# Re-timing of the feed-forward GEMMs, maxima evacuation, attention-output copy and final combine across the slots of the hand-synchronised pipeline

A Trainium2 kernel in raw Bass, reviewed for correctness before it was run.

## The reference

~~~python
import numpy as np
import jax
import jax.numpy as jnp
def _softmax(x, axis=-1):
    return jax.nn.softmax(x, axis=axis)
def _gelu(x):
    return jax.nn.gelu(x, approximate=True)
def _silu(x):
    return jax.nn.silu(x)
def _sigmoid(x):
    return jax.nn.sigmoid(x)
def _layernorm(x, axis=-1, eps=1e-05):
    m = jnp.mean(x, axis=axis, keepdims=True)
    v = jnp.var(x, axis=axis, keepdims=True)
    return (x - m) / jnp.sqrt(v + eps)
def _scatter_add(tgt, idx, src, axis=0):
    return tgt.at[idx].add(src)
def _segment_sum(src, seg, n):
    return jax.ops.segment_sum(src, seg, n)
kernel_name = 'mk_xattn_ffn_d1_seqx_r8_6cfca1'
def setup_inputs(seed: int=0):
    np.random.seed(seed)
    _w = jnp.asarray
    def _rec_inputs():
        import jax
        import jax.numpy as jnp
        _rk = jax.random.key(seed)
        x = 7.22e-05 + 1 * jax.random.normal(jax.random.fold_in(_rk, 1), (16, 128, 256), jnp.float32)
        _lenS = 128 - jax.random.randint(jax.random.fold_in(_rk, 7), (16,), 0, max(1, 128 // 4) + 1, jnp.int32)
        _lenS2 = 128 - jax.random.randint(jax.random.fold_in(_rk, 8), (16,), 0, max(1, 128 // 4) + 1, jnp.int32)
        _ctx_2048P = jax.random.normal(jax.random.fold_in(_rk, 11), (16, 16, 256), jnp.float32)
        _ctx_2048c = jax.random.dirichlet(jax.random.fold_in(_rk, 511), 0.3 * jnp.ones((16,), jnp.float32), (16, 128))
        _ctx_2048t = jnp.einsum('bsk,bkd->bsd', _ctx_2048c, _ctx_2048P)
        _ctx_2048t = _ctx_2048t * jax.lax.rsqrt(jnp.mean(jnp.square(_ctx_2048t)) + 1e-12) * 0.953939
        ctx_2048 = 4.13588e-05 + 0.999923 * (_ctx_2048t + 0.3 * jax.random.normal(jax.random.fold_in(_rk, 611), (16, 128, 256), jnp.float32))
        return (x, ctx_2048)
    x, ctx_2048 = _rec_inputs()
    def _L0_xattn_setup():
        import jax, jax.numpy as jnp
        import numpy as np
        N_HEAD = 8
        key = jax.random.key(seed)
        k1, k2, k3 = jax.random.split(key, 3)
        B, D, L = (4, 128, 256)
        q = jax.random.normal(k1, (B, D, L), dtype=jnp.float32)
        k = jax.random.normal(k2, (B, D, L), dtype=jnp.float32)
        v = jax.random.normal(k3, (B, D, L), dtype=jnp.float32)
        gamma = jnp.ones((), dtype=jnp.float32)
        return {'q': q, 'k': k, 'v': v, 'gamma': gamma}
    _L0_xattn_all = _L0_xattn_setup()
    _L0_xattn_in = {k: v for k, v in _L0_xattn_all.items() if k in ('gamma',)}
    del _L0_xattn_all
    def _L0_ffn_setup():
        import jax, jax.numpy as jnp
        import numpy as np
        H = 256
        key = jax.random.key(seed)
        ks = jax.random.split(key, 10)
        s = 1.0 / np.sqrt(H)
        x = jax.random.normal(ks[0], (4, 256, H), dtype=jnp.float32)
        Wg = jax.random.uniform(ks[1], (2, H), jnp.float32, -s, s)
        W0a = jax.random.uniform(ks[2], (2 * H, H), jnp.float32, -s, s)
        b0a = jax.random.uniform(ks[3], (2 * H,), jnp.float32, -s, s)
        W0b = jax.random.uniform(ks[4], (H, 2 * H), jnp.float32, -s, s)
        b0b = jax.random.uniform(ks[5], (H,), jnp.float32, -s, s)
        W1a = jax.random.uniform(ks[6], (2 * H, H), jnp.float32, -s, s)
        b1a = jax.random.uniform(ks[7], (2 * H,), jnp.float32, -s, s)
        W1b = jax.random.uniform(ks[8], (H, 2 * H), jnp.float32, -s, s)
        b1b = jax.random.uniform(ks[9], (H,), jnp.float32, -s, s)
        return {'x': x, 'Wg': Wg, 'W0a': W0a, 'b0a': b0a, 'W0b': W0b, 'b0b': b0b, 'W1a': W1a, 'b1a': b1a, 'W1b': W1b, 'b1b': b1b}
    _L0_ffn_all = _L0_ffn_setup()
    _L0_ffn_in = {k: v for k, v in _L0_ffn_all.items() if k in ('Wg', 'W0a', 'b0a', 'W0b', 'b0b', 'W1a', 'b1a', 'W1b', 'b1b')}
    del _L0_ffn_all
    return {'x': x, 'ctx_2048': ctx_2048, 'L0_xattn_gamma': _L0_xattn_in['gamma'], 'L0_ffn_Wg': _L0_ffn_in['Wg'], 'L0_ffn_W0a': _L0_ffn_in['W0a'], 'L0_ffn_b0a': _L0_ffn_in['b0a'], 'L0_ffn_W0b': _L0_ffn_in['W0b'], 'L0_ffn_b0b': _L0_ffn_in['b0b'], 'L0_ffn_W1a': _L0_ffn_in['W1a'], 'L0_ffn_b1a': _L0_ffn_in['b1a'], 'L0_ffn_W1b': _L0_ffn_in['W1b'], 'L0_ffn_b1b': _L0_ffn_in['b1b']}
def reference(x, ctx_2048, L0_xattn_gamma, L0_ffn_Wg, L0_ffn_W0a, L0_ffn_b0a, L0_ffn_W0b, L0_ffn_b0b, L0_ffn_W1a, L0_ffn_b1a, L0_ffn_W1b, L0_ffn_b1b):
    import jax
    import jax.numpy as jnp
    def _L0_xattn_ref(q, k, v, gamma):
        import jax, jax.numpy as jnp
        import numpy as np
        N_HEAD = 8
        B, Dq, Lq = q.shape
        Dv, Lk = (v.shape[-2], v.shape[-1])
        h = N_HEAD
        dq = Dq // h
        dv = Dv // h
        qh = q.reshape(B, h, dq, Lq)
        kh = k.reshape(B, h, dq, Lk)
        vh = v.reshape(B, h, dv, Lk)
        scale = 1.0 / jnp.sqrt(jnp.asarray(dq, dtype=q.dtype))
        qk = jnp.einsum('bhdq,bhdl->bhql', qh, kh) * scale
        sm = jax.nn.softmax(qk, axis=-1)
        ret = jnp.einsum('bhql,bhdl->bhdq', sm, vh)
        ret = ret.reshape(B, Dv, Lq)
        return gamma * ret
    def _L0_ffn_ref(x, Wg, W0a, b0a, W0b, b0b, W1a, b1a, W1b, b1b):
        import jax, jax.numpy as jnp
        import numpy as np
        H = 256
        scores = jax.nn.softmax(jnp.einsum('bsh,eh->bse', x, Wg), axis=-1)
        top_expert = jnp.argmax(scores, axis=-1)
        h0 = jax.nn.gelu(jnp.einsum('bsh,fh->bsf', x, W0a) + b0a, approximate=False)
        out0 = jnp.einsum('bsf,hf->bsh', h0, W0b) + b0b
        h1 = jax.nn.relu(jnp.einsum('bsh,fh->bsf', x, W1a) + b1a)
        out1 = jnp.einsum('bsf,hf->bsh', h1, W1b) + b1b
        mask0 = (top_expert == 0).astype(x.dtype)[..., None]
        return out0 * mask0 + out1 * (1.0 - mask0)
    x = x + _L0_xattn_ref(_layernorm(x, axis=-1), ctx_2048, ctx_2048, L0_xattn_gamma)
    x = x + _L0_ffn_ref(_layernorm(x, axis=-1), L0_ffn_Wg, L0_ffn_W0a, L0_ffn_b0a, L0_ffn_W0b, L0_ffn_b0b, L0_ffn_W1a, L0_ffn_b1a, L0_ffn_W1b, L0_ffn_b1b)
    return x
_drawn_inputs = setup_inputs
def setup_inputs(seed=0):
    import zlib
    import numpy as np
    out = dict(_drawn_inputs(seed))
    spreads = {}
    factors = {'L0_ffn_b0a': 6.217, 'L0_ffn_b0b': 2.916, 'L0_ffn_b1a': 5.067, 'L0_ffn_b1b': 2.784}
    for name, (base, spread) in spreads.items():
        noise = np.random.default_rng([zlib.crc32(name.encode()), seed]).standard_normal(out[name].shape)
        drawn = base * np.exp(spread * noise) if base else spread * noise
        out[name] = jnp.asarray(drawn.astype(out[name].dtype))
    for name, factor in factors.items():
        out[name] = (out[name] * factor).astype(out[name].dtype)
    return out
~~~

## The kernel before

This version passed the check below.

~~~python
from contextlib import ExitStack
import concourse.bass as bass
from concourse import mybir
F32 = mybir.dt.float32
F32R = mybir.dt.float32r
BF16 = mybir.dt.bfloat16
ACT = mybir.ActivationFunctionType
ALU = mybir.AluOpType
AX = mybir.AxisListType
B, C, L = 16, 128, 256
HEADS = 8
DH = C // HEADS
LC = L // 128
EXPERTS = 2
HID = 2 * L
HM = HID // 128
UNITS = EXPERTS * HM
EPS = 1e-5
SCALE = float(DH) ** -0.5
PAIRS = HEADS // 2
SLOTS = B * PAIRS
Q_PART = (1, 1, 0)
K_PART = (2, 3, 2)
STACK = DH * len(Q_PART)
ROWS = STACK + 2
STACK_INC = 2 * len(Q_PART) * 16
LEAD = 7
AHEAD = 4
EARLY = {2: -5, 3: -2}
QK = 3
XV = 4
X1 = 8
def build(nc, qkin, xvin, w1, w2, b1, b2, wg, gamma, out):
    with ExitStack() as stack:
        def sb(name, shape, dt=F32):
            return stack.enter_context(nc.sbuf_tensor(name, shape, dt))
        def pb(name, shape, dt=F32):
            return stack.enter_context(nc.psum_tensor(name, shape, dt))
        def sem(name):
            return stack.enter_context(nc.semaphore(name))
        qk = sb("qk", [128, QK, 2, L])
        parts = sb("parts", [128, 2, 4, L], F32R)
        qkst = sb("qkst", [128, 4, PAIRS, 2, L], F32R)
        xv = sb("xv", [128, XV, 2, L])
        vt = sb("vt", [128, 2, LC * HEADS, 32])
        w1t = sb("w1t", [128, LC, EXPERTS, HID])
        w2t = sb("w2t", [128, UNITS, L])
        b1t = sb("b1t", [128, UNITS])
        wgb = sb("wgb", [128, EXPERTS, L])
        wgd = sb("wgd", [128, L])
        gam = sb("gam", [128, 1])
        identf = sb("identf", [128, 128])
        onesb = sb("onesb", [128, 128], BF16)
        power = sb("power", [128, 1])
        bias_f = sb("bias_f", [128, EXPERTS * L])
        bias_r = sb("bias_r", [128, EXPERTS * L])
        bias_p = sb("bias_p", [128, 3, EXPERTS * L], BF16)
        bias_rows = sb("bias_rows", [128, EXPERTS * L], BF16)
        mv1 = sb("mv1", [128, 2, 16])
        mv2 = sb("mv2", [128, 2, 16])
        nmax = sb("nmax", [128, 2, LC, 2, PAIRS])
        mhigh = sb("mhigh", [HEADS, 2, L], F32R)
        mlow = sb("mlow", [HEADS, 2, L], F32R)
        P = sb("P", [128, 2, PAIRS, 2, LC, L])
        ods = sb("ods", [128, 2, L])
        rden = sb("rden", [128, LC * HEADS])
        attT = sb("attT", [128, LC, C])
        x1 = sb("x1", [128, X1, L])
        xn = sb("xn", [128, 2, L])
        gate_prod = sb("gate_prod", [128, L])
        lead = sb("lead", [128, X1])
        mask = sb("mask", [128, X1, EXPERTS])
        xnT = sb("xnT", [128, 2, LC, 2 * C])
        hid = sb("hid", [128, UNITS, 2 * C])
        yt = sb("yt", [128, 2, L])
        y = sb("y", [128, 2, L])
        smax = pb("smax", [128, 2, LC, L])
        st = pb("st", [128, 2, LC, L])
        od = pb("od", [128, 2 * L])
        ff = [pb(f"ff{n}", [128, 2, 2 * C]) for n in range(2)]
        tr = pb("tr", [128, 2, LC, 128])
        s_qk = [sem(f"s_qk{n}") for n in range(QK)]
        s_xv = [sem(f"s_xv{n}") for n in range(XV)]
        s_w1, s_w2, s_small = sem("s_w1"), sem("s_w2"), sem("s_small")
        s_stk = [sem(f"s_stk{n}") for n in range(4)]
        s_mst = [sem(f"s_mst{n}") for n in range(4)]
        s_st = [sem(f"s_st{n}") for n in range(2)]
        s_const, s_ones, s_kones, s_kones_p, s_bias, s_wgd, s_vones = map(
            sem, ("s_const", "s_ones", "s_kones", "s_kones_p", "s_bias", "s_wgd", "s_vones"))
        s_stat1, s_aggr1, s_var1, s_rstd1, s_qn = map(sem, ("s_stat1", "s_aggr1", "s_var1", "s_rstd1", "s_qn"))
        s_hi, s_lo, s_k0hi, s_k0lo = map(sem, ("s_hi", "s_lo", "s_k0hi", "s_k0lo"))
        s_smax, s_max, s_mT, s_mhi, s_mrow = map(sem, ("s_smax", "s_max", "s_mT", "s_mhi", "s_mrow"))
        s_sc, s_exp, s_vt, s_pv = map(sem, ("s_sc", "s_exp", "s_vt", "s_pv"))
        s_ods, s_odT, s_rden, s_attT, s_aT, s_x1 = map(
            sem, ("s_ods", "s_odT", "s_rden", "s_attT", "s_aT", "s_x1"))
        s_stat2, s_aggr2, s_var2, s_rstd2, s_xn = map(sem, ("s_stat2", "s_aggr2", "s_var2", "s_rstd2", "s_xn"))
        s_lead, s_mask = sem("s_lead"), sem("s_mask")
        s_xT, s_xTc = sem("s_xT"), sem("s_xTc")
        s_g1, s_hid, s_g2 = sem("s_g1"), sem("s_hid"), sem("s_g2")
        s_y0, s_y = sem("s_y0"), sem("s_y")
        block = stack.enter_context(nc.Block())
        def prepared(n):
            return [c for c in range(2, B) if EARLY.get(c, PAIRS * (c - AHEAD) + 2) == n]
        def stack_copy(eng, c, e, r):
            qp, kp = Q_PART[r], K_PART[r]
            eng.dma_start(qkst[64 * e + DH * r:64 * e + DH * (r + 1), c % 4, :, :, :].bitcast(F32),
                          parts[64 * e:64 * e + 64, c % 2, qp:kp + 1:kp - qp, :].bitcast(F32)
                          ).then_inc(s_stk[c % 4], 16)
        @block.sync
        def _(sp):
            def load_qk(c):
                if c >= QK:
                    sp.wait_ge(s_lo, c - QK + 1)
                sp.dma_start(qk[:, c % QK, :, :].rearrange("p n l -> p (n l)"), qkin[c]).then_inc(s_qk[c % QK], 16)
            def load_xv(c):
                if c >= XV:
                    sp.wait_ge(s_x1, c - XV + 1)
                sp.dma_start(xv[:, c % XV, :, :].rearrange("p n l -> p (n l)"), xvin[c]).then_inc(s_xv[c % XV], 16)
            def stacks(c):
                if c >= 4:
                    sp.wait_ge(s_sc, PAIRS * (c - 3))
                for r in range(3):
                    sp.wait_ge((s_hi, s_lo, s_lo)[r], c + 1)
                    for e in range(2):
                        stack_copy(sp, c, e, r)
            def max_rows(c):
                for n, part in enumerate((mhigh, mlow)):
                    sp.wait_ge((s_mhi, s_mrow)[n], c + 1)
                    sp.dma_start(qkst[STACK + n:STACK + n + 65:64, c % 4, :, 0, :].bitcast(F32),
                                 part[:, c % 2, :].bitcast(F32)).then_inc(s_mst[c % 4], 16)
            def store(b):
                sp.wait_ge(s_y, b + 1)
                sp.dma_start(out[b], y[:, b % 2, :]).then_inc(s_st[b % 2], 16)
            load_qk(0)
            load_qk(1)
            sp.wait_ge(s_kones, 1)
            sp.wait_ge(s_kones_p, 1)
            sp.wait_ge(s_hi, 1)
            sp.wait_ge(s_k0hi, 1)
            stack_copy(sp, 0, 0, 0)
            sp.wait_ge(s_k0lo, 1)
            stack_copy(sp, 0, 0, 1)
            sp.wait_ge(s_lo, 1)
            stack_copy(sp, 0, 0, 2)
            load_qk(2)
            stacks(1)
            sp.dma_start(wgb[:, :, :].rearrange("p a c -> p (a c)"), wg.partition_broadcast(128)).then_inc(s_small, 16)
            sp.dma_start(bias_f[:, :], b2.partition_broadcast(128)).then_inc(s_small, 16)
            sp.dma_start(gam[:, :], gamma.partition_broadcast(128)).then_inc(s_small, 16)
            sp.dma_start(b1t[:, :], b1).then_inc(s_small, 16)
            max_rows(0)
            load_xv(0)
            load_qk(3)
            stacks(2)
            load_xv(1)
            load_qk(4)
            sp.dma_start(w1t[:, :, :, :].rearrange("p a e f -> p (a e f)"), w1).then_inc(s_w1, 16)
            sp.dma_start(w2t[:, :, :].rearrange("p u l -> p (u l)"), w2).then_inc(s_w2, 16)
            load_xv(2)
            max_rows(1)
            stacks(3)
            load_qk(5)
            for b in range(B):
                if 1 <= b and b + 1 < B:
                    max_rows(b + 1)
                if b + 3 < B:
                    load_xv(b + 3)
                if b + 4 < B:
                    stacks(b + 4)
                if b + 6 < B:
                    load_qk(b + 6)
                if b >= 5:
                    store(b - 5)
            for b in range(B - 5, B):
                store(b)
            for n in range(2):
                sp.wait_ge(s_st[n], 16 * (B // 2))
        @block.gpsimd
        def _(pool):
            def rstd(b, mv, s_var, s_rstd):
                pool.wait_ge(s_var, b + 1)
                pool.tensor_tensor(mv[:, b % 2, 11:12], mv[:, b % 2, 10:11], power[:, :], ALU.pow).then_inc(s_rstd, 1)
            def low(c):
                pool.wait_ge(s_hi, c + 1)
                pool.tensor_tensor(parts[:, c % 2, 0:4:3, :], qk[:, c % QK, :, :], parts[:, c % 2, 1:3, :],
                                   ALU.subtract).then_inc(s_lo, 1)
            def pad_values(b):
                pool.wait_ge(s_xv[b % XV], 16 * (b // XV + 1))
                if b >= 2:
                    pool.wait_ge(s_pv, b - 1)
                pool.tensor_copy(vt[:, b % 2, :, 0:DH], xv[:, b % XV, 1, :].rearrange("p (h d) -> p h d", d=DH)).then_inc(s_vt, 1)
            def masks(b):
                pool.wait_ge(s_lead, b + 1)
                for e, op in enumerate((ALU.is_ge, ALU.is_lt)):
                    pool.tensor_scalar(mask[:, b % X1, e:e + 1], lead[:, b % X1:b % X1 + 1], 0.0, None,
                                       op).then_inc(s_mask, 1)
            pool.memset(power[:, :], -0.5).then_inc(s_const, 1)
            pool.wait_ge(s_const, 1)
            pool.memset(qkst[96:128, :, :, 1, :].rearrange("p s j l -> p (s j) l").bitcast(F32), 1.0).then_inc(s_kones_p, 1)
            pool.wait_ge(s_kones_p, 1)
            pool.wait_ge(s_k0hi, 1)
            pool.tensor_tensor(parts[:, 0, 3, :], qk[:, 0, 1, :], parts[:, 0, 2, :], ALU.subtract).then_inc(s_k0lo, 1)
            rstd(0, mv1, s_var1, s_rstd1)
            rstd(1, mv1, s_var1, s_rstd1)
            pool.memset(identf[:, :], 0.0).then_inc(s_const, 1)
            pool.wait_ge(s_const, 2)
            pool.affine_select(out=identf[:, :], in_=identf[:, :], compare_op=ALU.not_equal, fill=1.0,
                               base=0, pattern=[[-1, 128]], channel_multiplier=1).then_inc(s_const, 1)
            low(1)
            pool.memset(vt[:, :, :, DH:].rearrange("p s h d -> p (s h) d"), 0.0).then_inc(s_vones, 1)
            pool.wait_ge(s_vones, 1)
            pool.memset(vt[:, :, :, DH:DH + 1].rearrange("p s h d -> p (s h) d"), 1.0).then_inc(s_vones, 1)
            pool.wait_ge(s_vones, 2)
            for n in range(-LEAD, SLOTS):
                b, j = divmod(n, PAIRS)
                for c in prepared(n):
                    rstd(c, mv1, s_var1, s_rstd1)
                    low(c)
                if n == -1:
                    pad_values(0)
                if b < 0:
                    continue
                if j == 2 and b + 1 < B:
                    pad_values(b + 1)
                if j == 0 and b >= 2:
                    rstd(b - 2, mv2, s_var2, s_rstd2)
                if j == 2 and b >= 2:
                    masks(b - 2)
            rstd(B - 2, mv2, s_var2, s_rstd2)
            masks(B - 2)
            rstd(B - 1, mv2, s_var2, s_rstd2)
            masks(B - 1)
        @block.vector
        def _(dve):
            def moments(b, src, mv, s_stat, s_aggr, s_var):
                m = mv[:, b % 2, :]
                dve.bn_stats(m[:, 0:6], src).then_inc(s_stat, 1)
                dve.wait_ge(s_stat, b + 1)
                dve.bn_aggr(m[:, 8:10], m[:, 0:6]).then_inc(s_aggr, 1)
                dve.wait_ge(s_aggr, b + 1)
                dve.tensor_scalar_add(m[:, 10:11], m[:, 9:10], EPS).then_inc(s_var, 1)
            def moments1(c):
                dve.wait_ge(s_qk[c % QK], 16 * (c // QK + 1))
                moments(c, qk[:, c % QK, 0, :], mv1, s_stat1, s_aggr1, s_var1)
            def q_norm(c):
                m = mv1[:, c % 2, :]
                dve.wait_ge(s_rstd1, c + 1)
                dve.tensor_scalar(qk[:, c % QK, 0, :], qk[:, c % QK, 0, :], m[:, 8:9], m[:, 11:12],
                                  ALU.subtract, ALU.mult).then_inc(s_qn, 1)
            def take_max(c, j):
                dve.wait_ge(s_smax, PAIRS * c + j + 1)
                if j == 0 and c >= 2:
                    dve.wait_ge(s_mT, c - 1)
                dve.tensor_reduce(nmax[:, c % 2, :, :, j].rearrange("p a e -> p e a"), smax[:, :, :, :], AX.X, ALU.max,
                                  negate=True).then_inc(s_max, 1)
            def max_parts(c):
                dve.wait_ge(s_mhi, c + 1)
                if c >= 2:
                    dve.wait_ge(s_mst[(c - 2) % 4], 32 * ((c - 2) // 4 + 1))
                dve.tensor_tensor(mlow[:, c % 2, :], tr[0:HEADS, 1, :, :].rearrange("p a t -> p (a t)"),
                                  mhigh[:, c % 2, :], ALU.subtract).then_inc(s_mrow, 1)
            def normalise(b):
                dve.wait_ge(s_odT, b + 1)
                by_head = od[:, :].rearrange("p (n d) -> p n d", d=32)
                dve.reciprocal(rden[:, :], by_head[:, :, DH]).then_inc(s_rden, 1)
                dve.wait_ge(s_rden, b + 1)
                dve.tensor_tensor(attT[:, :, :].rearrange("p a (h d) -> p (a h) d", d=DH), by_head[:, :, 0:DH],
                                  rden[:, :].unsqueeze(2).to_broadcast([128, LC * HEADS, DH]),
                                  ALU.mult).then_inc(s_attT, 1)
            def residual(b):
                dve.wait_ge(s_aT, b + 1)
                if b == 0:
                    dve.wait_ge(s_small, 64)
                dve.wait_ge(s_xv[b % XV], 16 * (b // XV + 1))
                if b >= X1:
                    dve.wait_ge(s_y, b - X1 + 1)
                dve.scalar_tensor_tensor(out=x1[:, b % X1, :], in0=od[:, 0:L], scalar=gam[:, 0:1], in1=xv[:, b % XV, 0, :],
                                         op0=ALU.mult, op1=ALU.add).then_inc(s_x1, 1)
            def moments2(b):
                dve.wait_ge(s_x1, b + 1)
                moments(b, x1[:, b % X1, :], mv2, s_stat2, s_aggr2, s_var2)
            def x_norm(b):
                m = mv2[:, b % 2, :]
                dve.wait_ge(s_rstd2, b + 1)
                if b >= 2:
                    dve.wait_ge(s_xT, b - 1)
                dve.tensor_scalar(xn[:, b % 2, :], x1[:, b % X1, :], m[:, 8:9], m[:, 11:12],
                                  ALU.subtract, ALU.mult).then_inc(s_xn, 1)
            def gate(b):
                dve.wait_ge(s_xn, b + 1)
                if b == 0:
                    dve.wait_ge(s_wgd, 1)
                dve.tensor_tensor_reduce(out=gate_prod[:, :], in0=xn[:, b % 2, :], in1=wgd[:, :], scale=1.0,
                                         scalar=0.0, op0=ALU.mult, op1=ALU.add,
                                         accum_out=lead[:, b % X1:b % X1 + 1]).then_inc(s_lead, 1)
            def final(b):
                t = b % 2
                dve.wait_ge(s_g2, b + 1)
                dve.wait_ge(s_mask, 2 * (b + 1))
                dve.scalar_tensor_tensor(out=yt[:, t, :], in0=ff[t][:, 0, :], scalar=mask[:, b % X1, 0:1],
                                         in1=x1[:, b % X1, :], op0=ALU.mult, op1=ALU.add).then_inc(s_y0, 1)
                dve.wait_ge(s_y0, b + 1)
                if b >= 2:
                    dve.wait_ge(s_st[t], 16 * (b // 2))
                dve.scalar_tensor_tensor(out=y[:, t, :], in0=ff[t][:, 1, :], scalar=mask[:, b % X1, 1:2],
                                         in1=yt[:, t, :], op0=ALU.mult, op1=ALU.add).then_inc(s_y, 1)
            def gate_and_bias():
                dve.memset(onesb[:, :], 1.0).then_inc(s_ones, 1)
                dve.memset(bias_rows[:, :], 0.0).then_inc(s_ones, 1)
                dve.wait_ge(s_small, 64)
                dve.tensor_tensor(wgd[:, :], wgb[:, 0, :], wgb[:, 1, :], ALU.subtract).then_inc(s_wgd, 1)
                dve.tensor_copy(bias_p[:, 0, :], bias_f[:, :]).then_inc(s_bias, 1)
                dve.wait_ge(s_bias, 1)
                dve.tensor_tensor(bias_r[:, :], bias_f[:, :], bias_p[:, 0, :], ALU.subtract).then_inc(s_bias, 1)
                dve.wait_ge(s_bias, 2)
                dve.tensor_copy(bias_p[:, 1, :], bias_r[:, :]).then_inc(s_bias, 1)
                dve.wait_ge(s_bias, 3)
                dve.tensor_tensor(bias_p[:, 2, :], bias_r[:, :], bias_p[:, 1, :], ALU.subtract).then_inc(s_bias, 1)
                dve.wait_ge(s_bias, 4)
                dve.wait_ge(s_ones, 2)
                for n in range(3):
                    dve.tensor_copy(bias_rows[32 * n:32 * n + 1, :], bias_p[32 * n:32 * n + 1, n, :]).then_inc(s_bias, 1)
            dve.memset(qkst[32:64, :, :, 1, :].rearrange("p s j l -> p (s j) l").bitcast(F32), 1.0).then_inc(s_kones, 1)
            moments1(0)
            q_norm(0)
            dve.wait_ge(s_qn, 1)
            dve.tensor_copy(parts[:, 0, 1, :], qk[:, 0, 0, :]).then_inc(s_hi, 1)
            dve.wait_ge(s_hi, 1)
            dve.tensor_tensor(parts[:, 0, 0, :], qk[:, 0, 0, :], parts[:, 0, 1, :], ALU.subtract).then_inc(s_lo, 1)
            moments1(1)
            q_norm(1)
            for n in range(-LEAD, SLOTS):
                b, j = divmod(n, PAIRS)
                c, k = divmod(n + LEAD, PAIRS)
                if c < B:
                    take_max(c, k)
                for p in prepared(n):
                    moments1(p)
                for p in prepared(n - 1):
                    q_norm(p)
                if k == 0 and 1 <= c <= B:
                    max_parts(c - 1)
                if n == -1:
                    gate_and_bias()
                if j == 0 and b >= 2:
                    residual(b - 2)
                    moments2(b - 2)
                    if b >= 6 and b % 2 == 0:
                        final(b - 5)
                if j == 1 and b >= 2:
                    x_norm(b - 2)
                    gate(b - 2)
                if j == 3 and b >= 1:
                    normalise(b - 1)
                    if b >= 5 and b % 2:
                        final(b - 5)
            residual(B - 2)
            moments2(B - 2)
            final(B - 5)
            x_norm(B - 2)
            gate(B - 2)
            normalise(B - 1)
            residual(B - 1)
            moments2(B - 1)
            x_norm(B - 1)
            gate(B - 1)
            for b in range(B - 4, B):
                final(b)
        @block.scalar
        def _(act):
            def high(c):
                act.wait_ge(s_qn, c + 1)
                if c >= 2:
                    act.wait_ge(s_stk[(c - 2) % 4], STACK_INC * ((c - 2) // 4 + 1))
                act.activation(parts[:, c % 2, 1:3, :], qk[:, c % QK, :, :], ACT.Copy).then_inc(s_hi, 1)
            def exp(b, j):
                if j == 0 and b >= 2:
                    act.wait_ge(s_pv, b - 1)
                act.wait_ge(s_sc, PAIRS * b + j + 1)
                act.activation(P[:, b % 2, j, :, :, :].rearrange("p e a l -> p (e a l)"),
                               st[:, :, :, :].rearrange("p e a l -> p (e a l)"), ACT.Exp,
                               scale=SCALE).then_inc(s_exp, 1)
            def copy_max(c):
                if c >= 2:
                    act.wait_ge(s_mst[(c - 2) % 4], 32 * ((c - 2) // 4 + 1))
                act.wait_ge(s_mT, c + 1)
                act.activation(mhigh[:, c % 2, :], tr[0:HEADS, 1, :, :].rearrange("p a t -> p (a t)"),
                               ACT.Copy).then_inc(s_mhi, 1)
            def copy_od(b):
                act.wait_ge(s_pv, b + 1)
                act.activation(ods[:, :, :].rearrange("p g l -> p (g l)"), od[:, :], ACT.Copy).then_inc(s_ods, 1)
            def copy_xT(b):
                act.wait_ge(s_xT, b + 1)
                act.activation(xnT[:, b // 2 % 2, :, b % 2 * C:(b % 2 + 1) * C], tr[:, 0, :, :],
                               ACT.Copy).then_inc(s_xTc, 1)
            def hidden(i, u):
                if u % 2 == 0:
                    act.wait_ge(s_g1, UNITS // 2 * i + u // 2 + 1)
                if u == 0 and i:
                    act.wait_ge(s_g2, 2 * i)
                act.activation(hid[:, u, :], ff[u // 2 % 2][:, u % 2, :],
                               ACT.Gelu if u < HM else ACT.Relu, bias=b1t[:, u:u + 1]).then_inc(s_hid, 1)
            act.wait_ge(s_qk[0], 16)
            act.activation(parts[:, 0, 2, :], qk[:, 0, 1, :], ACT.Copy).then_inc(s_k0hi, 1)
            act.wait_ge(s_kones, 1)
            act.wait_ge(s_kones_p, 1)
            act.wait_ge(s_hi, 1)
            act.wait_ge(s_k0hi, 1)
            stack_copy(act, 0, 1, 0)
            act.wait_ge(s_k0lo, 1)
            stack_copy(act, 0, 1, 1)
            act.wait_ge(s_lo, 1)
            stack_copy(act, 0, 1, 2)
            high(1)
            for n in range(-LEAD, SLOTS):
                b, j = divmod(n, PAIRS)
                c, k = divmod(n + LEAD, PAIRS)
                if b >= 0:
                    exp(b, j)
                if k == 0 and 1 <= c <= B:
                    copy_max(c - 1)
                for p in prepared(n - 2):
                    high(p)
                if j == 0 and b >= 5 and b % 2:
                    for u in range(6, 8):
                        hidden((b - 5) // 2, u)
                if j == 1 and b >= 1:
                    if b >= 4 and b % 2 == 0:
                        if b == 4:
                            act.wait_ge(s_small, 64)
                        for u in range(4):
                            hidden((b - 4) // 2, u)
                    copy_od(b - 1)
                if j == 3 and b >= 2:
                    copy_xT(b - 2)
                    if b >= 4 and b % 2 == 0:
                        for u in range(4, 6):
                            hidden((b - 4) // 2, u)
            for u in range(4):
                hidden(B // 2 - 2, u)
            copy_od(B - 1)
            copy_xT(B - 2)
            for u in range(4, 8):
                hidden(B // 2 - 2, u)
            copy_xT(B - 1)
            for u in range(UNITS):
                hidden(B // 2 - 1, u)
        @block.tensor
        def _(pe):
            def maxima(c, j):
                s = c % 4
                if j == 0:
                    pe.wait_ge(s_stk[s], STACK_INC * (c // 4 + 1))
                if c or j:
                    pe.wait_ge(s_max, PAIRS * c + j)
                for a in range(LC):
                    for e in range(2):
                        rows = slice(64 * e, 64 * e + STACK)
                        mm = pe.matmul(smax[:, e, a, :], qkst[rows, s, j, 0, a * 128:(a + 1) * 128],
                                       qkst[rows, s, j, 1, :], start=True, stop=True)
                mm.then_inc(s_smax, 1)
            def scores(b, j):
                s = b % 4
                if j == 0:
                    pe.wait_ge(s_mst[s], 32 * (b // 4 + 1))
                if b or j:
                    pe.wait_ge(s_exp, PAIRS * b + j)
                for a in range(LC):
                    for e in range(2):
                        rows = slice(64 * e, 64 * e + ROWS)
                        mm = pe.matmul(st[:, e, a, :], qkst[rows, s, j, 1, a * 128:(a + 1) * 128],
                                       qkst[rows, s, j, 0, :], start=True, stop=True)
                mm.then_inc(s_sc, 1)
            def values(b):
                pe.wait_ge(s_exp, PAIRS * (b + 1))
                pe.wait_ge(s_vt, b + 1)
                if b:
                    pe.wait_ge(s_x1, b)
                for e in range(2):
                    for a in range(LC):
                        for j in range(PAIRS):
                            mm = pe.matmul(od[32 * j:32 * j + 32, e * L:(e + 1) * L], vt[:, b % 2, HEADS * a + PAIRS * e + j, :],
                                           P[:, b % 2, j, e, a, :], start=a == 0, stop=a == LC - 1)
                mm.then_inc(s_pv, 1)
            def transpose_od(b):
                pe.wait_ge(s_ods, b + 1)
                for a in range(LC):
                    for e in range(2):
                        mm = pe.transpose(od[:, (2 * a + e) * 128:(2 * a + e + 1) * 128],
                                          ods[:, e, a * 128:(a + 1) * 128], identf[:, :])
                mm.then_inc(s_odT, 1)
            def transpose_att(b):
                pe.wait_ge(s_attT, b + 1)
                for a in range(LC):
                    mm = pe.transpose(od[:, a * 128:(a + 1) * 128], attT[:, a, :], identf[:, :])
                mm.then_inc(s_aT, 1)
            def transpose_max(c, after):
                pe.wait_ge(s_max, PAIRS * (c + 1))
                if after:
                    pe.wait_ge(s_xTc, after)
                if c:
                    pe.wait_ge(s_mrow, c)
                for a in range(LC):
                    mm = pe.transpose(tr[0:HEADS, 1, a, :], nmax[:, c % 2, a, :, :].rearrange("p e j -> p (e j)"),
                                      identf[:, :])
                mm.then_inc(s_mT, 1)
            def transpose_x(b, after):
                pe.wait_ge(s_xn, b + 1)
                if b:
                    pe.wait_ge(s_xTc, b)
                pe.wait_ge(s_mrow, after)
                for a in range(LC):
                    mm = pe.transpose(tr[:, 0, a, :], xn[:, b % 2, a * 128:(a + 1) * 128], identf[:, :])
                mm.then_inc(s_xT, 1)
            def gemm1(i, u):
                e, m = divmod(u, HM)
                if u == 0:
                    pe.wait_ge(s_xTc, 2 * i + 2)
                    if i == 0:
                        pe.wait_ge(s_w1, 16)
                if u in (0, 2) and i:
                    pe.wait_ge(s_y, 2 * i - 1 + u // 2)
                if u >= 4 and u % 2 == 0:
                    pe.wait_ge(s_hid, UNITS * i + u - 2)
                for a in range(LC):
                    mm = pe.matmul(ff[u // 2 % 2][:, u % 2, :], w1t[:, a, e, m * 128:(m + 1) * 128],
                                   xnT[:, i % 2, a, :], start=a == 0, stop=a == LC - 1)
                if u % 2:
                    mm.then_inc(s_g1, 1)
            def gemm2(b, units):
                t = b % 2
                if 0 in units:
                    if b == 0:
                        pe.wait_ge(s_w2, 16)
                        pe.wait_ge(s_bias, 7)
                        pe.wait_ge(s_ones, 2)
                    pe.wait_ge(s_hid, UNITS * (b // 2) + (UNITS if t else UNITS - 2))
                    pe.matmul(ff[t][:, :, :], onesb[:, :], bias_rows[:, :], start=True, stop=False)
                for u in units:
                    if u == UNITS - 2 and t == 0:
                        pe.wait_ge(s_hid, UNITS * (b // 2 + 1))
                    mm = pe.matmul(ff[t][:, u // HM, :], hid[:, u, t * C:(t + 1) * C],
                                   w2t[:, u, :], start=False, stop=u == UNITS - 1)
                if UNITS - 1 in units:
                    mm.then_inc(s_g2, 1)
            for n in range(-LEAD, SLOTS):
                b, j = divmod(n, PAIRS)
                c, k = divmod(n + LEAD, PAIRS)
                if b >= 0:
                    scores(b, j)
                if c < B:
                    maxima(c, k)
                if k == 0 and 1 <= c <= B:
                    if c == 1:
                        pe.wait_ge(s_const, 3)
                    transpose_max(c - 1, max(0, b - 2))
                even = b >= 4 and b % 2 == 0
                odd = b >= 5 and b % 2
                if j == 0:
                    if b >= 2:
                        transpose_att(b - 2)
                    if even:
                        for u in range(0, 4):
                            gemm1((b - 4) // 2, u)
                    if odd:
                        gemm2(b - 5, range(0, 5))
                if j == 1 and b >= 1:
                    if b == 1:
                        pe.wait_ge(s_vones, 2)
                    values(b - 1)
                if j == 2:
                    if b >= 2:
                        transpose_x(b - 2, min(b + 2, B))
                    if even:
                        for u in range(4, 6):
                            gemm1((b - 4) // 2, u)
                    if odd:
                        gemm2(b - 5, range(5, 8))
                        gemm2(b - 4, range(0, 2))
                if j == 3 and b >= 1:
                    transpose_od(b - 1)
                    if even:
                        for u in range(6, 8):
                            gemm1((b - 4) // 2, u)
                    if odd:
                        gemm2(b - 4, range(2, 8))
            transpose_att(B - 2)
            for u in range(0, 4):
                gemm1(B // 2 - 2, u)
            values(B - 1)
            transpose_x(B - 2, B)
            transpose_od(B - 1)
            for u in range(4, 8):
                gemm1(B // 2 - 2, u)
            transpose_att(B - 1)
            gemm2(B - 4, range(0, 8))
            gemm2(B - 3, range(0, 4))
            transpose_x(B - 1, B)
            gemm2(B - 3, range(4, 8))
            for u in range(UNITS):
                gemm1(B // 2 - 1, u)
            for b in range(B - 2, B):
                gemm2(b, range(0, 8))
def kernel(x, ctx_2048, L0_xattn_gamma, L0_ffn_Wg, L0_ffn_W0a, L0_ffn_b0a, L0_ffn_W0b, L0_ffn_b0b,
           L0_ffn_W1a, L0_ffn_b1a, L0_ffn_W1b, L0_ffn_b1b):
    import concourse.bacc as bacc
    import numpy as np
    from concourse.bass_utils import run_bass_kernel_spmd
    f = np.ascontiguousarray
    ctx = np.asarray(ctx_2048)
    x = np.asarray(x)
    qk = np.stack([x, ctx], axis=2).reshape(B, 2, PAIRS, DH, 2, L).transpose(0, 1, 3, 2, 4, 5)
    v = ctx.reshape(B, HEADS, DH, LC, 128).transpose(0, 4, 3, 1, 2).reshape(B, 128, L)
    xv = np.stack([x, v], axis=2)
    w1 = np.stack([np.asarray(L0_ffn_W0a), np.asarray(L0_ffn_W1a)])
    w1 = w1.reshape(EXPERTS, HID, LC, 128).transpose(3, 2, 0, 1)
    w2 = np.stack([np.asarray(L0_ffn_W0b), np.asarray(L0_ffn_W1b)])
    w2 = w2.reshape(EXPERTS, L, HM, 128).transpose(3, 0, 2, 1)
    b1 = np.stack([np.asarray(L0_ffn_b0a), np.asarray(L0_ffn_b1a)]).reshape(UNITS, 128).T
    b2 = np.stack([np.asarray(L0_ffn_b0b), np.asarray(L0_ffn_b1b)])
    arrays = {
        "qk": f(qk.reshape(B, 128, -1)), "xv": f(xv.reshape(B, 128, -1)),
        "w1": f(w1.reshape(128, -1)), "w2": f(w2.reshape(128, -1)), "b1": f(b1),
        "b2": f(b2.reshape(-1)), "wg": f(np.asarray(L0_ffn_Wg).reshape(-1)),
        "gamma": f(np.asarray(L0_xattn_gamma).reshape(1)),
    }
    nc = bacc.Bacc("TRN2", target_bir_lowering=False, num_devices=1)
    args = [nc.dram_tensor(f"in_{n}", a.shape, F32, kind="ExternalInput").ap() for n, a in arrays.items()]
    out = nc.dram_tensor("out", (B, C, L), F32, kind="ExternalOutput").ap()
    build(nc, *args, out)
    r = run_bass_kernel_spmd(nc, [{f"in_{n}": a for n, a in arrays.items()}], core_ids=[0])
    return r.results[0]["out"]
~~~

## The change

The change spreads the feed-forward work more evenly over the four slots of each batch, so that PE, ACT and DVE wait less on each other. From batch 4 on, both halves of GEMM1 and all its activations fall in the even batch, and GEMM2 runs in blocks of four units. `copy_max` and `max_parts` move one slot later, `copy_od` moves to slot 2, and `final` runs earlier on DVE to free the `ff` banks sooner. Arithmetic, buffers and semaphores stay the same; only the program order of each engine changes.

~~~diff
--- before.py
+++ after.py
@@ -337,24 +337,24 @@
                 for p in prepared(n):
                     moments1(p)
                 for p in prepared(n - 1):
                     q_norm(p)
-                if k == 0 and 1 <= c <= B:
+                if (k == 0 and b < 4 or k == 1 and b >= 4) and 1 <= c <= B:
                     max_parts(c - 1)
                 if n == -1:
                     gate_and_bias()
                 if j == 0 and b >= 2:
+                    if b >= 6 and b % 2 == 0:
+                        final(b - 5)
                     residual(b - 2)
                     moments2(b - 2)
-                    if b >= 6 and b % 2 == 0:
-                        final(b - 5)
                 if j == 1 and b >= 2:
                     x_norm(b - 2)
                     gate(b - 2)
                 if j == 3 and b >= 1:
                     normalise(b - 1)
-                    if b >= 5 and b % 2:
-                        final(b - 5)
+                if j == 1 and b >= 5 and b % 2:
+                    final(b - 5)
             residual(B - 2)
             moments2(B - 2)
             final(B - 5)
             x_norm(B - 2)
@@ -416,27 +416,27 @@
                 b, j = divmod(n, PAIRS)
                 c, k = divmod(n + LEAD, PAIRS)
                 if b >= 0:
                     exp(b, j)
-                if k == 0 and 1 <= c <= B:
-                    copy_max(c - 1)
                 for p in prepared(n - 2):
                     high(p)
-                if j == 0 and b >= 5 and b % 2:
-                    for u in range(6, 8):
-                        hidden((b - 5) // 2, u)
-                if j == 1 and b >= 1:
-                    if b >= 4 and b % 2 == 0:
+                if k == 0 and 1 <= c <= B and b < 4:
+                    copy_max(c - 1)
+                if j == 1 and b >= 4:
+                    if b % 2 == 0:
                         if b == 4:
                             act.wait_ge(s_small, 64)
                         for u in range(4):
                             hidden((b - 4) // 2, u)
+                if j == 2 and b >= 1:
                     copy_od(b - 1)
+                    if b >= 4 and b + 2 <= B:
+                        copy_max(b + 1)
+                    if b >= 4 and b % 2 == 0:
+                        for u in range(4, 8):
+                            hidden((b - 4) // 2, u)
                 if j == 3 and b >= 2:
                     copy_xT(b - 2)
-                    if b >= 4 and b % 2 == 0:
-                        for u in range(4, 6):
-                            hidden((b - 4) // 2, u)
             for u in range(4):
                 hidden(B // 2 - 2, u)
             copy_od(B - 1)
             copy_xT(B - 2)
@@ -562,29 +562,27 @@
                     if even:
                         for u in range(0, 4):
                             gemm1((b - 4) // 2, u)
                     if odd:
-                        gemm2(b - 5, range(0, 5))
+                        gemm2(b - 5, range(4, 8))
                 if j == 1 and b >= 1:
                     if b == 1:
                         pe.wait_ge(s_vones, 2)
                     values(b - 1)
                 if j == 2:
+                    if even:
+                        for u in range(4, 8):
+                            gemm1((b - 4) // 2, u)
+                    if odd:
+                        gemm2(b - 4, range(0, 4))
                     if b >= 2:
                         transpose_x(b - 2, min(b + 2, B))
-                    if even:
-                        for u in range(4, 6):
-                            gemm1((b - 4) // 2, u)
-                    if odd:
-                        gemm2(b - 5, range(5, 8))
-                        gemm2(b - 4, range(0, 2))
                 if j == 3 and b >= 1:
                     transpose_od(b - 1)
                     if even:
-                        for u in range(6, 8):
-                            gemm1((b - 4) // 2, u)
+                        gemm2(b - 4, range(0, 4))
                     if odd:
-                        gemm2(b - 4, range(2, 8))
+                        gemm2(b - 4, range(4, 8))
             transpose_att(B - 2)
             for u in range(0, 4):
                 gemm1(B // 2 - 2, u)
             values(B - 1)
~~~

## The check

The check is the build for the chip, then a run in the instruction-level simulator with its race detector on. The run must end, and the outputs must be finite and agree with the reference within bounds. The ways it can end:

A. it passes
B. a data race: two accesses to the same memory (SBUF, PSUM or DRAM) that nothing orders, a PSUM bank conflict among them
C. a semaphore race: a wait that different increments can meet, or an increment or clear that is not ordered with a wait and can change what the wait sees
D. deadlock or hang: instructions wait on each other for ever, whether the build finds the cycle, the simulator stops, or the run times out
E. NaN or inf turns up in an output or on the way
F. wrong values: finite, but they differ from the reference by more than the check allows
G. a read of memory that was never written or still holds another tile's data, or an access out of bounds
H. the build refuses the kernel: no space, an operand or instruction that the hardware rules do not allow, or a check of the builder such as low-precision accumulation
I. the chip stops the program with an error

## The review, before the run

Since n + 7 = 4c + k, slot j=1 has k=0, c=b+2, and slot j=2 has k=1, c=b+2. Below, (b,j) names a slot.

**Call counts.**
- `copy_max` covers 0..4 at (b,1) for b=-1..3, and 5..15 at (b,2) for b=4..14 through `b + 2 <= B`. `max_parts` splits identically, so `s_mhi` and `s_mrow` both reach 16.
- `hidden(i, 0..3)` runs at (2i+4,1) and 4..7 at (2i+4,2), for i=0..5. The tail does 6 and 7.
- `gemm2(2i)` is split into 0..3 at (2i+4,3) and 4..7 at (2i+5,0). `gemm2(2i+1)` takes (2i+5,2) and (2i+5,3). The loop ends after batch 11 and the tail starts at `B - 4` = 12.
- `final` runs 0 at (5,1), 1 at (6,0), up to 10 at (15,1). The tail starts at 11.

**Bank `tr`, shared by maxima and x transposes (most exposed to the move).**
- `transpose_max(b+1)` at (b,1) waits for `s_xTc` >= b-2, which is `copy_xT(b-3)`, the last reader of the x half. It also waits for `s_mrow` >= b+1.
- ACT `copy_max` waits for `s_mT`, and DVE `max_parts` waits for `s_mhi`.
- `transpose_x(b-2, min(b+2,B))` waits for `s_mrow` >= b+2, and `copy_xT` waits for `s_xT`. No two engines hold the bank together.

**Deadlock around (b,2), b even.**
- PE runs `gemm1(i,4..7)` first, needing `s_hid` >= 8i+4 from ACT (b,1). It then blocks in `transpose_x` on DVE `max_parts(b+1)`.
- `max_parts` needs ACT `copy_max(b+1)`, which sits before `hidden(i,4..7)`. It needs only `transpose_max` from PE (b,1) and `s_mst` from two batches earlier.
- `copy_od(b-1)` ahead of it needs `values(b-1)`, also PE (b,1). No cycle.
- Had `transpose_x` stayed ahead of `gemm1`, the order would also work, since `copy_max` precedes `hidden`.

**Banks `ff`.**
- `gemm1(i,0)` waits for `s_y` >= 2i-1, and u=2 for `s_y` >= 2i. The latter is `final(b-5)` at DVE (b,0), which needs `s_g2` from PE (b-1,3), an old mask and store b-7. None is later than the waiting PE.
- `gemm2(2i,0..3)` waits for `s_hid` >= 8i+6, so `ff[0]` has been read. The unit-6 wait, 8i+8, sits in the second block. `gemm2(2i+1)` waits for 8i+8.
- Between the two blocks of one batch PE writes only `st`, `smax`, `od` or `tr`. No `start=True` clears that `ff` bank's written-bits mid-group.
- `hid` reuse: `hidden(i,0)` waits for `s_g2` >= 2i, met at (2i+3,3).

**Bank `od`.** The chain is `values` -> `s_pv` -> `copy_od` -> `s_ods` -> `transpose_od` -> `s_odT` -> `normalise` -> `s_attT` -> `transpose_att` -> `s_aT` -> `residual` -> `s_x1` -> next `values`. Moving `copy_od` to (b,2) still precedes PE (b,3). Placing `final` before `residual` delays `s_x1` without adding a dependence on PE (b,1).

**SP.** Iteration b now blocks in `max_rows(b+1)` until DVE (b,2). `scores(b+1,0)` needs it at (b+1,0). The previous iteration needs at most `residual(b-2)`, `high(b+3)` at ACT (b,0), and the pool's `low(b+3)`. `final` at (b,·) needs store b-7 from iteration b-2, also earlier.

**Start-up.** At n=-3 ACT now runs `high(2)` before `copy_max(0)`. `high(2)` needs `q_norm(2)` (DVE n=-4) and `s_stk[0]` = 96 from batch 0's six stack copies. Neither depends on `copy_max(0)`.

**Other buffers found safe.**
- `mhigh`/`mlow` keep their `s_mst` waits.
- `xnT` is rewritten after `s_xT`, behind the older GEMM1 in PE order.
- `x1` and `mask` are eight deep, with `residual` waiting on `s_y`.
- `nmax` waits for `s_mT` >= c-1.
- PSUM still uses 8 banks.
- Shapes, dtypes, initialisation and the GEMM2 summation order are unchanged.

Least trusted is the ACT/DVE/PE triangle at (b,2) on `tr`, because a swapped order there would hang. The traced order closes it.

Chances: A 91%, B 3%, C 1%, D 3%, E 0.3%, F 1%, G 0.3%, H 0.3%, I 0.1%.

Forecast: A

## The result

The version passed the check.

## An earlier try

An earlier version of this change deadlocked:

~~~text
DeadlockException: Deadlock detected!
simulate(): machine quiescent with 10 timeline(s) still parked — deadlock:
  core 0 I-1408: parked on SemWait { wait: SyncWait { sync_type: semaphore, id: 160, ant_name: Some("s_g1"), wait_mode: sem_ge_imm, wait_value: Some(3), wait_reg: None }, receive_overhead_ns: 8 }
  core 0 I-1409: parked on DeviceAcquire { device: Engine { engine: Activation, component: WAIT_STAGE }, role: OTHER, parts: DeviceParts { mask: 65535, mode: 0 } }
  core 0 I-1411: parked on DeviceAcquire { device: Engine { engine: Activation, component: WAIT_STAGE }, role: OTHER, parts: DeviceParts { mask: 65535, mode: 0 } }
  core 0 I-1413: parked on DeviceAcquire { device: Engine { engine: Activation, component: WAIT_STAGE }, role: OTHER, parts: DeviceParts { mask: 65535, mode: 0 } }
  core 0 I-182: parked on SemWait { wait: SyncWait { sync_type: semaphore, id: 139, ant_name: Some("s_mhi"), wait_mode: sem_ge_imm, wait_value: Some(6), wait_reg: None }, receive_overhead_ns: 0 }
  core 0 I-2100: parked on SemWait { wait: SyncWait { sync_type: semaphore, id: 155, ant_name: Some("s_xn"), wait_mode: sem_ge_imm, wait_value: Some(3), wait_reg: None }, receive_overhead_ns: 12 }
[cut]
~~~

From that version to this one:

~~~diff
--- before.py
+++ after.py
@@ -338,7 +338,7 @@
                     moments1(p)
                 for p in prepared(n - 1):
                     q_norm(p)
-                if k == 0 and 1 <= c <= B:
+                if (k == 0 and b < 4 or k == 1 and b >= 4) and 1 <= c <= B:
                     max_parts(c - 1)
                 if n == -1:
                     gate_and_bias()
@@ -428,14 +428,11 @@
                         for u in range(4):
                             hidden((b - 4) // 2, u)
                 if j == 2 and b >= 1:
-                    if b >= 4 and b % 2 == 0:
-                        for u in range(4, 6):
-                            hidden((b - 4) // 2, u)
                     copy_od(b - 1)
                     if b >= 4 and b + 2 <= B:
                         copy_max(b + 1)
                     if b >= 4 and b % 2 == 0:
-                        for u in range(6, 8):
+                        for u in range(4, 8):
                             hidden((b - 4) // 2, u)
                 if j == 3 and b >= 2:
                     copy_xT(b - 2)
@@ -572,13 +569,13 @@
                         pe.wait_ge(s_vones, 2)
                     values(b - 1)
                 if j == 2:
-                    if b >= 2:
-                        transpose_x(b - 2, min(b + 2, B))
                     if even:
                         for u in range(4, 8):
                             gemm1((b - 4) // 2, u)
                     if odd:
                         gemm2(b - 4, range(0, 4))
+                    if b >= 2:
+                        transpose_x(b - 2, min(b + 2, B))
                 if j == 3 and b >= 1:
                     transpose_od(b - 1)
                     if even:
~~~

## Which parts matter

Each of these was run through the same check:

- the change without its part at lines 341 to 341 (from `if k == 0 and 1 <= c <= B:`) of the kernel before: passed the check
- the change without its part at lines 346 to 349 (from `residual(b - 2)`) of the kernel before: passed the check
- the change without its part at lines 355 to 428 (from `if b >= 5 and b % 2:`) of the kernel before: failed with a data race ("RaceCondition: Single-core race (core 0) / WRITE(mhigh) without proper synchronization with prior op READ(mhigh) that updates s_mst1 to 48, but this WRITE only waited on s_mst1 >= 32. The prior op is SDMA packets on HWDGE queue of SP (qSPDynamicHW) engines 0,1 (#78 on engine 0). / Prior Instruction I-182 :  SP DMACopy wait:S[s_mhi]>=6 out=[dt.float32@qkst_set+395264:[[524288, 2], [512, 4], [1, 256]]] in=[dt.float32@mhigh_set+256:[[512, 8], [1, 1], [1, 256]]] queue=qSPDynamicHW mode=Copy oob_is_err=True cce_op=AluOpType.bypass single_packet=False ant_dge_")

## Why

With n + 7 = 4c + k, slot (b,1) has k = 0 and c = b + 2, and (b,2) has k = 1.

**ACT, PE and DVE at (b,2).** The earlier try decides this one. Its log shows a wait on `s_g1` for 3, which is `hidden(0, 4)` at ACT (4,2), since 4·0 + 2 + 1 = 3. It also shows a wait on `s_xn` for 3, which is `transpose_x(2, 6)` at PE (4,2). In code order:
- ACT (4,2): `hidden(0, 4)` and `hidden(0, 5)` came first, then `copy_od(3)`, then `copy_max(5)`.
- PE (4,2): `transpose_x(2, 6)` came before `gemm1(0, 4..7)`, which raises `s_g1` to 3.
- DVE (4,1): `max_parts(5)`, which needs `s_mhi` >= 6, came before `x_norm(2)`, which raises `s_xn` to 3.

So ACT waited for PE, PE for DVE, and DVE for an ACT instruction behind the stuck one. The DVE wait is not among the printed lines. The printed `s_mhi` wait, I-182, carries the number that the later race report gives to an SP DMA.

The passing version cuts the cycle twice. ACT runs `copy_max(b + 1)` before `hidden`. Its own waits are for `transpose_max` from PE (b,1) and older `s_mst` counts, and `copy_od` ahead of it waits for `values` from PE (b,1). PE runs `gemm1` before `transpose_x`, and u = 6 needs `s_hid` >= 8i + 4, raised at ACT (b,1).

By the code either cut is enough; neither was run alone. Moving `max_parts` is not such a cut. `pe.wait_ge(s_mrow, after)` in `transpose_x` asks for b + 2, so PE would still wait for `max_parts(b+1)` and, through it, for `copy_max(b+1)`. The run with line 341 restored passed, so that move is not needed once the other two are in.

**`mhigh`, one write per batch.** `max_rows(5)` starts its DMA on `s_mhi` >= 6. The next write of that half is `copy_max(7)`, which waits for `s_mst[1]` >= 64. The run without lines 355 to 428 restored the `copy_max` at k = 0 for every batch and kept the new one at j = 2. `copy_max(5)` then ran twice. The second copy wrote `mhigh` while the DMA released by the first could still read it; the report names 48 as needed and 32 as waited for. This shows that the `b < 4` and `b >= 4` split must be disjoint. It is not a clean test of the rest of that part, whose removal also puts `final` back and would repeat `hidden` units 6 and 7.

**`ff` banks.** `gemm2(2i)` opens `ff[0]` at (2i+4,3) after `s_hid` >= 8i + 6, when units 4 and 5 have been read, and closes it at (2i+5,0). In between PE writes only `st`, `smax` and `od`, so no `start=True` touches that bank. Unit 6 still waits for 8i + 8. The next `gemm1`, that of i + 1, waits for `s_y` >= 2i + 1 and, at u = 2, for 2i + 2, so `final(2i)` and `final(2i+1)` have read their banks.

**`final` before `residual`.** `final(b - 5)` at DVE (b,0) needs `s_g2` from PE (b-1,3). The old order passed too, so this placement is not needed for correctness.

**`tr` and `od`.** `transpose_x` waits for `s_mrow` >= min(b + 2, B) and `transpose_max` for `s_xTc` >= b - 2. `copy_od` at (b,2) lies between `values` at PE (b,1) and `transpose_od` at PE (b,3).

**Not settled.** No run isolates the PE regrouping or the `copy_od` move, and no run shows whether the change is faster.

## On a chip

The pass says nothing about speed, and no timing is shown. The Trainium skill, "ScalarE: Activation LUTs", puts exp and gelu in different table sets and each switch at about 2.7 µs, so what the regrouped `hidden` calls cost between the `exp` calls has to be measured on a chip.

## The review in hindsight

The forecast of A was right. The deciding step was the walk round (b,2): it placed `copy_max` before `hidden(i,4..7)` on ACT and `gemm1` before `transpose_x` on PE, and found that `copy_max` needs only `transpose_max` from PE (b,1) and `s_mst` from two batches earlier. It also named this triangle as least trusted "because a swapped order there would hang". The earlier try had the swapped order and hung there.

The remark that `transpose_x` ahead of `gemm1` "would also work, since `copy_max` precedes `hidden`" follows from the code; that order was not run.

The call counts, with `copy_max` over 0..4 and then 5..15, also mattered. The run that broke this split gave a race on `mhigh`.

One small gap: the walk names only `max_parts` as what `transpose_x` blocks on. It also waits for `s_xn`, the wait the deadlock log prints. The conclusion is unaffected, because `x_norm(b-2)` at DVE (b,1) needs neither the `gemm1` nor the `copy_max` of slot (b,2).

## What to carry to other kernels

When calls move between slots of a hand-synchronised pipeline, write down each engine's order inside the slot and follow every wait to its producer, then look at what stands ahead of that producer on its own engine. The earlier try hung though each of the waits printed had a producer in the code. When a call is split into an old and a new place, check that the two conditions are disjoint and cover every trip; here a second `copy_max` of one batch wrote `mhigh` while the DMA released by the first could still read it, which was reported as a data race.
